# A change to a kernel

A Trainium2 kernel in raw Bass. Each change is traced through the code before it is run; then its result is given, and at the end why.

## The inputs

From the reference program:

~~~python
kernel_name = 'mk_hybrid_d1_jaxref_r8_2bd4e3'
~~~

The reference program's inputs, by name, type and shape:

~~~text
L0_attn_a_x: float32 [4, 512, 256]
L0_attn_a_w_qkv: float32 [256, 768]
L0_attn_a_b_qkv: float32 [768]
L0_attn_a_pool_q: float32 [4, 256]
L0_attn_a_w_lm_qkv: float32 [256, 768]
L0_attn_a_b_lm_qkv: float32 [768]
L0_attn_a_w_lm_out: float32 [256, 256]
L0_attn_a_b_lm_out: float32 [256]
L0_attn_a_w_l2t_q: float32 [256, 256]
L0_attn_a_b_l2t_q: float32 [256]
L0_attn_a_w_l2t_out: float32 [256, 256]
L0_attn_a_b_l2t_out: float32 [256]
L0_attn_a_w_lm_kv: float32 [256, 512]
L0_attn_a_b_lm_kv: float32 [512]
L0_attn_a_w_out: float32 [256, 256]
L0_attn_a_b_out: float32 [256]
L0_attn_a_w_gate: float32 [256, 32]
L0_attn_a_b_gate: float32 [32]
L0_attn_b_weight_qkv: float32 [384, 256]
L0_attn_b_weight_proj: float32 [256, 256]
L0_ffn_wg: float32 [8, 256]
L0_ffn_sh_gate: float32 [512, 256]
L0_ffn_sh_up: float32 [512, 256]
L0_ffn_sh_down: float32 [256, 512]
L0_ffn_ex_gate: float32 [8, 512, 256]
L0_ffn_ex_up: float32 [8, 512, 256]
L0_ffn_ex_down: float32 [8, 256, 512]
~~~

## The kernel

This version passes the check below. Parts that the changes do not touch are left out, as marked.

~~~python
from contextlib import ExitStack
import numpy as np
import concourse.bass as bass
from concourse import mybir
F32 = mybir.dt.float32
BF16 = mybir.dt.bfloat16
I32 = mybir.dt.int32
U32 = mybir.dt.uint32
ALU = mybir.AluOpType
ACT = mybir.ActivationFunctionType
AX = mybir.AxisListType
P = 128
B, L, D = 4, 512, 256
T = L // P
NT = B * T
KC = D // P
LN_EPS = 1e-5
# ... lines 18 to 30 left out
SEQ, BATCH = B, L
# ... lines 32 to 35 left out
E, TOPK, FF = 8, 2, 512
NW = E + 1
# ... lines 38 to 44 stand in the diff
    f = np.float32
    inv = (f(1.0) / f(10000.0) ** (np.arange(0, DH, 2, dtype=f) / f(DH))).astype(f)
# ... lines 47 to 87 left out
    tab["tilestart"] = np.broadcast_to(np.arange(ROUTED) * float(P), (P, ROUTED))
# ... lines 89 to 105 left out
def build(nc, x_d, const_d, table_d, wa_d, pq_d, ba_d, ra_d, wb_d, pb_d, wg_d, we_d, out_d):
    with ExitStack() as ctx:
        x = ctx.enter_context(nc.sbuf_tensor("x", [P, NT, D], F32))
# ... lines 109 to 119 stand in the diff
def table(stage, name, rows=slice(0, P)):
    off, n = TABLE_AT[name]
    return stage[rows, off:off + n]
def attention_a(nc, x, cst, mean, rstd, bank, x_d, const_d, table_d, wa_d, pq_d, ba_d, ra_d, slots_x):
    with ExitStack() as ctx:
        def sb(name, shape, dt=F32):
            return ctx.enter_context(nc.sbuf_tensor(name, shape, dt))
        def sem(name):
            return ctx.enter_context(nc.semaphore(name))
# ... lines 129 to 141 left out
        st6 = sb("st6", [P, NT, 6])
        mv = sb("mv", [P, NT, 2])
        newton = sb("newton", [P, 2, NT])
        xn = sb("xn", [P, T, D])
# ... lines 146 to 188 left out
        stage = kd[:, :, :, :, :].rearrange("p a b c d -> p (a b c d)").bitcast(F32)
# ... lines 190 to 210 left out
        ident = const(cst, "ident")
# ... lines 212 to 222 left out
        def _(sp):
            xv = x_d.rearrange("b (t p) d -> b p t d", p=P)
            for b in range(B):
                sp.dma_start(x[:, b * T:(b + 1) * T, :], xv[b]).then_inc(d_x[b], 16)
                if b == 0:
                    sp.dma_start(cst[:, :], const_d).then_inc(d_w, 16)
                    sp.dma_start(stage[:, 0:TABLE.shape[1]], table_d).then_inc(d_w, 16)
                    sp.dma_start(rb[:, :], ra_d).then_inc(d_w, 16)
                    sp.dma_start(ba[:, :], ba_d).then_inc(d_w, 16)
# ... lines 232 to 238 stand in the diff
        def _(pool):
            pool.memset(zero[:, :], 0.0).then_inc(c_zero, 1)
# ... lines 241 to 245 left out
            with pool.Fori(0, B) as b:
                pool.wait_ge(batch_open, b + 1)
                for t in range(T):
                    pool.wait_ge(xn_ready, b * T + t + 1)
# ... lines 250 to 404 left out
                def step(ins):
                    count[0] += 1
                    link(ins, b, PER, count[0])
# ... lines 408 to 610 left out
        def _(pe):
            def mm(out, lhs, rhs, start=True, stop=True):
                return pe.matmul(out, lhs, rhs, start=start, stop=stop, skip_group_check=True)
            pe.wait_ge(d_w, 96)
            pe.wait_ge(c_cast, 9)
            with pe.Fori(0, B) as b:
# ... lines 617 to 772 left out
                def turn(t, hf):
                    pe.wait_ge(d_w, 96)
                    if hf == 0:
                        pe.wait_ge(r_ready, b * T + t + 1)
                    if 2 * t + hf >= 1:
                        pe.wait_ge(ol_ready, b * 16 + 2 * (2 * t + hf))
                    for j in range(4):
                        ins = pe.transpose(bank[6][0:S, j * P:(j + 1) * P], r_sb[:, 4 * hf + j, :], ident)
                    ins.then_inc(r_t, 1)
# ... lines 782 to 854 left out
                for t in range(T):
# ... lines 856 to 860 left out
                    for k in range(KC):
# ... lines 862 to 868 stand in the diff
        def sem(name):
            return ctx.enter_context(nc.semaphore(name))
        wh = sb("wh", [P, 3 * NW, WCOL], BF16)
        wl = sb("wl", [P, 3 * NW, WCOL], BF16)
        stage = sb("stage", [P, 3, WCOL])
# ... lines 874 to 882 stand in the diff
        prob = sb("prob", [P, NT, E])
        key = sb("key", [P, NT, E])
        eq = sb("eq", [P, NT, E])
        pick = sb("pick", [P, 2, NT, E])
        pickb = sb("pickb", [P, NT, E], BF16)
        trib = sb("trib", [P, P], BF16)
        onesb = sb("onesb", [P, P], BF16)
        best = sb("best", [P, 8, NT])
        seg = sb("seg", [P, 4, E])
# ... lines 892 to 896 left out
        weight = sb("weight", [P, 2, NT])
        xs = sb("xs", [P, 2, D])
# ... lines 899 to 904 left out
        ysb = work[:, 4 * FF:4 * FF + 2 * D].rearrange("p (a n) -> p a n", a=2)
# ... lines 906 to 933 stand in the diff
        sstat = sb("sstat", [P, 3, SEQ, NH])
        block = ctx.enter_context(nc.Block())
        def pair(s, t=0):
# ... lines 937 to 942 stand in the diff
            sp.dma_start(wb[:, :, :], wb_d).then_inc(d_b, 16)
# ... lines 944 to 949 stand in the diff
            BEHIND = 5
# ... lines 951 to 1006 stand in the diff
                sp.dma_start(out_v[b], x[:, b * T:(b + 1) * T, :]).then_inc(done, 16)
            sp.wait_ge(done, 16 * B)
        @block.gpsimd
        def _(pool):
            for m in range(3):
# ... lines 1012 to 1055 stand in the diff
                    act.activation(xh[:, par, :, :].rearrange("p k c -> p (k c)"), bank[X][:, 0:D],
                                   ACT.Copy).then_inc(xh_ready, 1)
                def gates(j, par):
                    act.wait_ge(gu, n0 + j + 1)
                    act.activation(sg[:, par, :], bank[G[par]][:, :], ACT.Silu).then_inc(sg_ready, 1)
                def h_high(j, par):
                    act.wait_ge(h_t, n0 + j + 1)
                    act.activation(hTh[:, par, :, :].rearrange("p c t -> p (c t)"), bank[HT][:, :],
# ... lines 1064 to 1114 stand in the diff
                    for s in range(SEQ):
                        n = c * SEQ + s
                        act.wait_ge(b_ot, n + 1)
                        if n >= 2:
# ... lines 1119 to 1124 stand in the diff
        @block.vector
        def _(dve):
            steps = [0]
            def step(ins):
# ... lines 1129 to 1181 stand in the diff
                step(dve.tensor_reduce(tiles, wv, AX.X, ALU.add))
                bv = wide[:, 0:E * E].rearrange("p (e f) -> p e f", e=E)
                step(dve.tensor_tensor(bv, tiles.unsqueeze(1).broadcast_to([P, E, E]),
# ... lines 1185 to 1194 stand in the diff
                tv = wide[:, :].rearrange("p (j e) -> p j e", e=E)
                step(dve.tensor_tensor(tv, starts.unsqueeze(2).broadcast_to([P, ROUTED, E]),
                                       end.unsqueeze(1).broadcast_to([P, ROUTED, E]), ALU.is_ge))
                step(dve.tensor_reduce(etab_f[:, :], tv, AX.X, ALU.add))
                step(dve.tensor_scalar(etab_f[:, :], etab_f[:, :], float(E - 1), 1.0, ALU.min, ALU.add))
                step(dve.tensor_scalar(etab[:, NT:TILES], etab_f[:, :], 3.0, None, ALU.mult))
# ... lines 1201 to 1218 stand in the diff
                    dve.tensor_tensor(xl[:, par, :, :].rearrange("p k c -> p (k c)"), bank[X][:, 0:D],
                                      xh[:, par, :, :].rearrange("p k c -> p (k c)"), ALU.subtract)\
                       .then_inc(xl_ready, 1)
                def hidden(j, par):
                    dve.wait_ge(sg_ready, n0 + j + 1)
                    dve.tensor_tensor(hh[:, par, :], bank[U[par]][:, :], sg[:, par, :], ALU.mult).then_inc(h_ready, 1)
                def h_low(j, par):
                    dve.wait_ge(hTh_ready, n0 + j + 1)
# ... lines 1227 to 1239 stand in the diff
                            dve.tensor_copy(wh[:, bass.ds(3 * i + m, 1), :], stage[:, m:m + 1, :]).then_inc(w_hi, 1)
                    for par in range(2):
# ... lines 1242 to 1280 stand in the diff
                        for t in range(s + 1):
# ... lines 1282 to 1287 stand in the diff
                    for s in range(SEQ):
                        own = sc[:, pair(s):pair(s) + s + 1, :]
# ... lines 1290 to 1302 left out
                    for s in range(SEQ):
                        for t in range(s + 1):
# ... lines 1305 to 1307 left out
                            dve.tensor_tensor(prod[:, pair(s, t), :].rearrange("p (g r d) -> p g r d", g=NKV, r=4),
                                              vv, pp, ALU.mult).then_inc(b_mul, 1)
# ... lines 1310 to 1317 left out
                    for s in range(SEQ):
                        n = c * SEQ + s
# ... lines 1320 to 1359 stand in the diff
                        pe.wait_ge(xl_ready, n0 + j)
                    pe.wait_ge(xs_in[par], 16 * (layer * PER[par] + (nth if nth is not None else j // 2) + 1))
# ... lines 1362 to 1369 left out
                def gate_up(j, par, e, waits=True):
                    pe.wait_ge(xl_ready, n0 + j + 1)
                    if waits:
                        pe.wait_ge(h_ready, n0 + j - 1)
                    outs = (bank[G[par]][:, :], bank[U[par]][:, :])
                    for k in range(KC):
                        for m in range(2):
                            mm(outs[m], xh[:, par, k, :], weights(e, 0, m, k, FF), k == 0, False)
                            mm(outs[m], xh[:, par, k, :], weights(e, 1, m, k, FF), False, False)
# ... lines 1379 to 1388 stand in the diff
                        ins = mm(bank[Y][:, 0:D], hTl[:, par, c, :], weights(e, 0, 2, c, D), False, c == FC - 1)
                    ins.then_inc(y_ps, 1)
                def turn_hidden(j, par):
                    pe.wait_ge(h_ready, n0 + j + 1)
# ... lines 1393 to 1395 left out
                def expert(j):
                    return pe.snap(pe.value_load(etab[0:1, bass.ds(j, 1)], min_val=0, max_val=3 * E))
                rows_in(0, 0, waits=False)
                rows_in(1, 1)
                pe.wait_ge(w_lo, 3)
# ... lines 1401 to 1420 stand in the diff
                down(j - 2, 0, expert(j - 2))
                turn_hidden(j - 1, 1)
                down(j - 1, 1, expert(j - 1))
                turn_hidden(j, 0)
# ... lines 1425 to 1433 stand in the diff
                            pe.wait_ge(b_q, n - 1)
# ... lines 1435 to 1441 stand in the diff
                        project(c + 1)
                    for s in range(SEQ):
# ... lines 1444 to 1452 left out
                        if n >= 2:
                            pe.wait_ge(b_x, n - 1)
# ... lines 1455 to 1460 left out
def kernel(**inputs):
# ... lines 1462 to 1473 left out
    cols = [bk, bk[swap], bq, bq[swap], blm[0:D], blm[D:2 * D], a["attn_a_b_lm_out"], a["attn_a_b_l2t_q"],
# ... lines 1475 to 1485 left out
    wg = chunks(a["ffn_wg"].T)
# ... lines 1487 to 1498 left out
~~~

## The check

Each version is built for the chip and then run in the instruction-level simulator with its race detector on. The run must end, and the outputs must be finite and agree with the reference within bounds. A version can fail by a data race, a semaphore race, a deadlock, NaN or inf, wrong values, a read of memory that it has not written, or a refusal by the build. The simulator fills memory that was never written with NaN and refuses most reads of bytes that still belong to an earlier tile. The race detector takes semaphore waits and drains, with what follows from them, as order. Queue order serves between TensorE's matmuls and transposes, except in the row-tile case below; on another engine it does not order a compute instruction's write after an earlier compute instruction's read, whatever the distance. It also counts as data races, when nothing orders them, two engines on one PSUM bank and 32-partition quadrant, reads included; two matmuls from different row tiles of one tiling mode into one bank and quadrant; and two Pool instructions in which different Q7 cores both read or both write the same 16 partitions, the cores being counted from each operand's start partition. A wait on an engine's compute instruction covers its earlier compute instructions. Most reads of SBUF or PSUM bytes last written under another tensor's name are refused, padding included.

## Change 1, to the kernel above

~~~diff
--- before.py
+++ after.py
@@ -38,7 +38,7 @@
 FC = FF // P
 ROUTED = (NT * P * TOPK - E) // P + E
 TILES = NT + ROUTED
-SLOTS = TILES * P
+SLOTS = ROUTED * P
 WCOL = KC * FF
 def constants():
     p = np.arange(P)
@@ -109,11 +109,12 @@
         cst = ctx.enter_context(nc.sbuf_tensor("cst", [P, CONST.shape[1]], F32))
         mean = ctx.enter_context(nc.sbuf_tensor("mean", [P, NT], F32))
         rstd = ctx.enter_context(nc.sbuf_tensor("rstd", [P, NT], F32))
+        rows_s = nc.dram_tensor("rows_s", (NT * P, D), F32, kind="Internal").ap()
         slots_x = nc.dram_tensor("slots_x", (SLOTS, D), F32, kind="Internal").ap()
         slots_y = nc.dram_tensor("slots_y", (SLOTS, D), F32, kind="Internal").ap()
         banks = [ctx.enter_context(nc.psum_tensor(f"bank{i}", [P, 512], F32)) for i in range(8)]
         attention_a(nc, x, cst, mean, rstd, banks, x_d, const_d, table_d, wa_d, pq_d, ba_d, ra_d, slots_x)
-        experts_and_attention_b(nc, x, cst, mean, rstd, banks, wb_d, pb_d, wg_d, we_d, slots_x, slots_y, out_d)
+        experts_and_attention_b(nc, x, cst, mean, rstd, banks, wb_d, pb_d, wg_d, we_d, rows_s, slots_x, slots_y, out_d)
 def const(cst, name, rows=slice(0, P)):
     off, n = CONST_AT[name]
     return cst[rows, off:off + n]
@@ -232,7 +233,7 @@
                     sp.dma_start(pq[:, :, :], pq_d).then_inc(d_w, 16)
                     sp.dma_start(w[:, :, :], wa_d).then_inc(d_w, 16)
             sp.wait_ge(c_zero, 1)
-            sp.dma_start(slots_x[NT * P:SLOTS, :].rearrange("(j p) d -> p j d", p=P),
+            sp.dma_start(slots_x.rearrange("(j p) d -> p j d", p=P),
                          zero[:, :].unsqueeze(1).broadcast_to([P, ROUTED, D])).then_inc(x_in, 16)
             sp.wait_ge(x_in, 16)
         @block.gpsimd
@@ -862,7 +863,7 @@
                         ins = mm(bank[4 + t][:, D:2 * D], oT[:, t % 2, k, :], wcol("out", k), k == 0, k == KC - 1)
                     ins.then_inc(y_ps, 1)
 DVE_LINKS_A = 31
-def experts_and_attention_b(nc, x, cst, mean, rstd, bank, wb_d, pb_d, wg_d, we_d, slots_x, slots_y, out_d):
+def experts_and_attention_b(nc, x, cst, mean, rstd, bank, wb_d, pb_d, wg_d, we_d, rows_s, slots_x, slots_y, out_d):
     with ExitStack() as ctx:
         def sb(name, shape, dt=F32):
             return ctx.enter_context(nc.sbuf_tensor(name, shape, dt))
@@ -874,9 +875,11 @@
         wb = sb("wb", [P, KC, QKVB])
         pb = sb("pb", [P, KC, D])
         wg = sb("wg", [P, KC, E])
-        st6 = sb("st6b", [P, NT, 6])
-        mv = sb("mvb", [P, NT, 2])
-        var = sb("var", [P, NT])
+        st6 = sb("st6b", [P, 2 * NT, 6])
+        mv = sb("mvb", [P, 2 * NT, 2])
+        var = sb("var", [P, 2 * NT])
+        mean = sb("meanb", [P, 2 * NT])
+        rstd = sb("rstdb", [P, 2 * NT])
         xn = sb("xnb", [P, NT, D])
         xT = sb("xTb", [P, 2, KC, P])
         oT = sb("oTb", [P, 2, KC, P])
@@ -906,28 +909,28 @@
         hTh = sb("hTh", [P, 2, FC, P], BF16)
         hTl = sb("hTl", [P, 2, FC, P], BF16)
         RING = 4
-        gat = sb("gat", [P, 3, RING, D])
+        gat = sb("gat", [P, 2, RING, D])
         d_stage = [sem(f"d_stage{m}") for m in range(3)]
         y_out = [sem("y_out_even"), sem("y_out_odd")]
         g_in = [sem(f"g_in{r}") for r in range(RING)]
-        s_in = [sem(f"s_in{r}") for r in range(RING)]
         PER = ((TILES + 1) // 2, TILES // 2)
-        d_b, w_hi, w_lo, casts = sem("d_b"), sem("w_hi"), sem("w_lo"), sem("casts")
-        (bstat, bvar, bstd, brs, xn_ready, xn_t, xT_ready, logits, r_sub, r_exp, r_step, pick_ready, ranks, slot_ready,
+        STORED = ((ROUTED + 1) // 2, ROUTED // 2)
+        d_b, shared_added, w_hi, w_lo, casts = sem("d_b"), sem("shared_added"), sem("w_hi"), sem("w_lo"), sem("casts")
+        (bstat, bvar, bstd, brs, xn_t, xT_ready, logits, r_sub, r_exp, r_step, pick_ready, ranks, slot_ready,
          xn_out, scattered) = [sem(n) for n in (
-             "bstat bvar bstd brs bxn_ready bxn_t bxT_ready logits r_sub r_exp r_step pick_ready ranks slot_ready "
+             "bstat bvar bstd brs bxn_t bxT_ready logits r_sub r_exp r_step pick_ready ranks slot_ready "
              "xn_out scattered").split()]
         (xs_t, xh_ready, xl_ready, gu, sg_ready, h_ready, h_t, hTh_ready, hTl_ready, y_ps, y_ready,
          combined) = [sem(n) for n in (
              "xs_t xh_ready xl_ready gu sg_ready h_ready h_t hTh_ready hTl_ready by_ps by_ready "
              "combined").split()]
+        xn_ready = [sem(f"bxn_ready{i}") for i in range(3)]
         xs_in = [sem("xs_in_even"), sem("xs_in_odd")]
         (b_qkv, b_q, b_mul, b_sub, b_exp, b_p, b_o, b_ot, b_oT, b_y, b_x, b_step, b_pool) = [sem(n) for n in (
             "b_qkv b_q b_mul b_sub b_exp b_p b_o b_ot b_oT b_y b_x b_step b_pool").split()]
-        done = sem("done")
+        done, brs_r = sem("done"), sem("brs_r")
         ident = const(cst, "ident")
         X, G, U, HT, Y = 0, (1, 2), (3, 4), 5, 6
-        FULL = NT * P
         qkv = stage[:, :, :].rearrange("p a b -> p (a b)").rearrange("p (c s n) -> p c s n", c=2, s=SEQ)
         prod = work[:, :].rearrange("p (a n) -> p a n", a=NPAIR)
         sc = sb("scb", [P, NPAIR, NH])
@@ -937,6 +940,8 @@
             return s * (s + 1) // 2 + t
         def tile_b(n):
             return (n % SEQ) * T + n // SEQ
+        def tile_moe(layer, n):
+            return n if layer == 0 else tile_b(n)
         @block.sync
         def _(sp):
             sp.dma_start(wg[:, :, :], wg_d).then_inc(d_b, 16)
@@ -944,6 +949,7 @@
             sp.dma_start(pb[:, :, :], pb_d).then_inc(d_b, 16)
             for m in range(3):
                 sp.dma_start(stage[:, m, :], we_d[0, m]).then_inc(d_stage[m], 16)
+            shared_rows = rows_s.rearrange("(j p) d -> j p d", p=P)
             rows_x = slots_x.rearrange("(j p) d -> j p d", p=P)
             rows_y = slots_y.rearrange("(j p) d -> j p d", p=P)
             we_v = we_d.rearrange("e m p n -> (e m) p n")
@@ -951,56 +957,46 @@
             assert E == NT // 2
             for layer in range(2):
                 first = layer == 0
-                for t in range(NT):
-                    sp.wait_ge(xn_ready, layer * 2 * NT + t + 1)
-                    sp.dma_start(rows_x[t], xn[:, t, :]).then_inc(xn_out, 16)
+                for n in range(NT):
+                    t = tile_moe(layer, n)
+                    sp.wait_ge(xn_ready[2 * layer], n + 1)
+                    sp.dma_start(shared_rows[t], xn[:, t, :]).then_inc(xn_out, 16)
                 sp.wait_ge(xn_out, (layer + 1) * 16 * NT)
-                def load(j, par):
-                    sp.dma_start(xs[:, par, :], rows_x[j]).then_inc(xs_in[par], 16)
+                def load(j, par, routed):
+                    sp.dma_start(xs[:, par, :], rows_x[j - NT] if routed else shared_rows[j]).then_inc(xs_in[par], 16)
                 def store(j, par):
-                    sp.wait_ge(y_ready, layer * TILES + j + 1)
-                    sp.dma_start(rows_y[j], ysb[:, par, :]).then_inc(y_out[par], 16)
+                    sp.wait_ge(y_ready, layer * ROUTED + j - NT + 1)
+                    sp.dma_start(rows_y[j - NT], ysb[:, par, :]).then_inc(y_out[par], 16)
                 for par in range(2):
                     if layer:
                         sp.wait_ge(xs_t, layer * TILES)
-                    load(par, par)
-                def tiles_of(i):
+                    load(par, par, False)
+                def tiles_of(i, routed):
                     for par in range(2):
                         sp.wait_ge(xs_t, layer * TILES + 2 * i + par - 1)
-                        load(2 * i + par, par)
-                        if not isinstance(i, int) or 2 * i + par >= BEHIND:
+                        load(2 * i + par, par, routed)
+                        if routed and (not isinstance(i, int) or 2 * i + par - BEHIND >= NT):
                             store(2 * i + par - BEHIND, 1 - par)
                 def weights_of(e):
                     for m in range(3):
                         sp.wait_ge(w_hi, 3 * e - 2 + m)
                         sp.wait_ge(w_lo, 3 * e - 2 + m)
                         sp.dma_start(stage[:, m, :], we_v[3 * e + m]).then_inc(d_stage[m], 16)
-                for i in (1, 2):
-                    tiles_of(i)
-                    if first:
-                        weights_of(i)
-                with sp.Fori(3, NT // 2) as i:
-                    tiles_of(i)
+                with sp.Fori(1, NT // 2) as i:
+                    tiles_of(i, False)
                     if first:
                         weights_of(i)
                 if first:
                     weights_of(E)
                 sp.wait_ge(scattered, (layer + 1) * 32 * NT)
-                with sp.Fori(NT // 2, TILES // 2) as i:
-                    tiles_of(i)
+                for i in range(NT // 2, NT // 2 + 3):
+                    tiles_of(i, True)
+                with sp.Fori(NT // 2 + 3, TILES // 2) as i:
+                    tiles_of(i, True)
                 sp.wait_ge(xs_t, layer * TILES + TILES - 2)
-                load(TILES - 1, 0)
+                load(TILES - 1, 0, True)
                 for j in range(TILES - 1 - BEHIND, TILES):
                     store(j, j % 2)
-                for t in range(NT):
-                    if t == 0:
-                        for par in range(2):
-                            sp.wait_ge(y_out[par], (layer + 1) * 16 * PER[par])
-                    if t >= RING:
-                        sp.wait_ge(combined, layer * NT + t - RING + 1)
-                    elif layer:
-                        sp.wait_ge(combined, layer * NT)
-                    sp.dma_start(gat[:, 2, t % RING, :], rows_y[t]).then_inc(s_in[t % RING], 16)
             out_v = out_d.rearrange("b (t p) d -> b p t d", p=P)
             for b in range(B):
                 sp.wait_ge(combined, NT + (b + 1) * T)
@@ -1012,44 +1008,47 @@
                 pool.wait_ge(w_hi, m + 1)
                 pool.tensor_tensor(wl[:, m, :], stage[:, m, :], wh[:, m, :], ALU.subtract).then_inc(w_lo, 1)
             for layer in range(2):
-                pool.wait_ge(slot_ready, layer + 1)
-                pool.wait_ge(xn_ready, layer * 2 * NT + NT)
-                for t in range(NT):
+                def scatter(t):
                     for k in range(2):
                         pool.indirect_dma_start(slots_x, bass.IndirectOffsetOnAxis(ap=slot_i[:, k, t:t + 1], axis=0),
                                                 xn[:, t, :], None).then_inc(scattered, 16)
-                if layer == 0:
-                    with pool.Fori(1, NW) as e:
+                for e in range(1, NW):
+                    if layer == 0:
                         for m in range(3):
                             pool.wait_ge(w_hi, 3 * e + m + 1)
-                            pool.tensor_tensor(wl[:, bass.ds(3 * e + m, 1), :], stage[:, m:m + 1, :],
-                                               wh[:, bass.ds(3 * e + m, 1), :], ALU.subtract).then_inc(w_lo, 1)
+                            pool.tensor_tensor(wl[:, 3 * e + m, :], stage[:, m, :], wh[:, 3 * e + m, :],
+                                               ALU.subtract).then_inc(w_lo, 1)
+                    if e == 1:
+                        pool.wait_ge(slot_ready, layer + 1)
+                        pool.wait_ge(xn_ready[2 * layer], NT)
+                    for t in range(3 * (e - 1), min(3 * e, NT)):
+                        scatter(t)
                 for par in range(2):
-                    pool.wait_ge(y_out[par], (layer + 1) * 16 * PER[par])
-                for t in range(NT):
-                    if t >= RING:
-                        pool.wait_ge(combined, layer * NT + t - RING + 1)
+                    pool.wait_ge(y_out[par], (layer + 1) * 16 * STORED[par])
+                for n in range(NT):
+                    t = tile_b(n) if layer == 0 else n
+                    if n >= RING:
+                        pool.wait_ge(combined, layer * NT + n - RING + 1)
                     for k in range(2):
-                        pool.indirect_dma_start(gat[:, k, t % RING, :], None, slots_y,
+                        pool.indirect_dma_start(gat[:, k, n % RING, :], None, slots_y,
                                                 bass.IndirectOffsetOnAxis(ap=slot_i[:, k, t:t + 1], axis=0))\
-                            .then_inc(g_in[t % RING], 16)
+                            .then_inc(g_in[n % RING], 16)
         @block.scalar
         def _(act):
             act.activation(trib[:, :], const(cst, "tri"), ACT.Copy).then_inc(casts, 1)
             act.activation(onesb[:, :], const(cst, "ones"), ACT.Copy).then_inc(casts, 1)
-            def std(n):
+            def std(n, cols=slice(0, NT)):
                 act.wait_ge(bvar, n + 1)
-                act.activation(var[:, :], var[:, :], ACT.Sqrt).then_inc(bstd, 1)
+                act.activation(var[:, cols], var[:, cols], ACT.Sqrt).then_inc(bstd, 1)
             def turned(n0):
                 for t in range(NT):
                     act.wait_ge(xn_t, n0 + t + 1)
                     act.activation(xT[:, t % 2, :, :].rearrange("p k c -> p (k c)"), bank[t % 2][:, 0:D],
                                    ACT.Copy).then_inc(xT_ready, 1)
             def moe(layer):
-                std(2 * layer)
+                if layer == 0:
+                    std(0)
                 turned(layer * 2 * NT)
-                act.wait_ge(r_sub, layer + 1)
-                act.activation(prob[:, :, :], prob[:, :, :], ACT.Exp).then_inc(r_exp, 1)
                 n0 = layer * TILES
                 def x_high(j, par):
                     act.wait_ge(xs_t, n0 + j + 1)
@@ -1064,51 +1063,57 @@
                                    ACT.Copy).then_inc(hTh_ready, 1)
                 def rows_out(j, par, nth):
                     act.wait_ge(y_ps, n0 + j + 1)
-                    if not isinstance(nth, int) or layer * PER[par] + nth:
-                        act.wait_ge(y_out[par], 16 * (layer * PER[par] + nth))
+                    if not isinstance(nth, int) or layer * STORED[par] + nth:
+                        act.wait_ge(y_out[par], 16 * (layer * STORED[par] + nth))
                     act.activation(ysb[:, par, :], bank[Y][:, 0:D], ACT.Copy).then_inc(y_ready, 1)
                 x_high(0, 0)
                 x_high(1, 1)
+                act.wait_ge(r_sub, layer + 1)
+                act.activation(prob[:, :, :], prob[:, :, :], ACT.Exp).then_inc(r_exp, 1)
                 gates(0, 0)
                 x_high(2, 0)
                 gates(1, 1)
                 h_high(0, 0)
-                def pair_of_tiles(i):
+                def pair_of_tiles(i, out):
                     for par in range(2):
                         j = 2 * i + par
                         x_high(j + 1, 1 - par)
-                        rows_out(j - 2, par, i - 1)
+                        if out:
+                            rows_out(j - 2, par, i - 1 - NT // 2)
                         gates(j, par)
                         h_high(j - 1, 1 - par)
-                pair_of_tiles(1)
-                with act.Fori(2, TILES // 2) as i:
-                    pair_of_tiles(i)
-                j = TILES - 1
-                rows_out(j - 2, 0, j // 2 - 1)
+                with act.Fori(1, NT // 2 + 1) as i:
+                    pair_of_tiles(i, False)
+                pair_of_tiles(NT // 2 + 1, True)
+                with act.Fori(NT // 2 + 2, TILES // 2) as i:
+                    pair_of_tiles(i, True)
+                j, last = TILES - 1, ROUTED // 2
+                rows_out(j - 2, 0, last - 1)
                 gates(j, 0)
                 h_high(j - 1, 1)
-                rows_out(j - 1, 1, j // 2 - 1)
+                rows_out(j - 1, 1, last - 1)
                 h_high(j, 0)
-                rows_out(j, 0, j // 2)
+                rows_out(j, 0, last)
             def attention_b():
-                std(1)
                 def turned_b(n):
                     act.wait_ge(xn_t, NT + n + 1)
                     act.activation(xT[:, n % 2, :, :].rearrange("p k c -> p (k c)"), bank[n % 2][:, 0:D],
                                    ACT.Copy).then_inc(xT_ready, 1)
                 def qkv_rows(c):
+                    turned_b(c * SEQ)
                     for s in range(SEQ):
                         n = c * SEQ + s
-                        if n + 1 < NT:
+                        if s + 1 < SEQ:
                             turned_b(n + 1)
                         act.wait_ge(b_qkv, n + 1)
                         if s == 0 and c >= 2:
                             act.wait_ge(b_mul, 2 * (c - 1) * NPAIR)
                         act.activation(qkv[:, c % 2, s, :], bank[2 + n % 2][:, 0:QKVB], ACT.Copy).then_inc(b_q, 1)
-                turned_b(0)
+                std(1, slice(0, SEQ))
                 qkv_rows(0)
                 for c in range(T):
                     if c + 1 < T:
+                        std(2 * c + 2, slice((c + 1) * SEQ, (c + 2) * SEQ))
                         qkv_rows(c + 1)
                     act.wait_ge(b_sub, c + 1)
                     act.activation(sc[:, :, :], sc[:, :, :], ACT.Exp, scale=SCALE_B).then_inc(b_exp, 1)
@@ -1119,6 +1124,10 @@
                             act.wait_ge(b_y, n - 1)
                         act.activation(oT[:, n % 2, :, :].rearrange("p k c -> p (k c)"), bank[4 + n % 2][:, 0:D],
                                        ACT.Copy).then_inc(b_oT, 1)
+                    if c + 1 < T:
+                        std(2 * c + 3, slice(NT + c * SEQ, NT + (c + 1) * SEQ))
+                    else:
+                        std(2 * T, slice(NT + c * SEQ, NT + (c + 1) * SEQ))
             moe(0)
             attention_b()
             moe(1)
@@ -1129,53 +1138,62 @@
                 steps[0] += 1
                 ins.then_inc(r_step, 1)
                 dve.wait_ge(r_step, steps[0])
-            def statistics(n, ready):
-                for t in range(NT):
-                    ready(t)
-                    dve.bn_stats(st6[:, t, :], x[:, t, :]).then_inc(bstat, 1)
-                for t in range(NT):
-                    dve.wait_ge(bstat, n * 2 * NT + t + 1)
-                    dve.bn_aggr(mv[:, t, :], st6[:, t, :]).then_inc(bstat, 1)
-                dve.wait_ge(bstat, (n + 1) * 2 * NT)
-                dve.tensor_copy(mean[:, :], mv[:, :, 0]).then_inc(brs, 1)
-                dve.tensor_scalar(var[:, :], mv[:, :, 1], LN_EPS, None, ALU.add).then_inc(bvar, 1)
-                dve.wait_ge(bstd, n + 1)
-                dve.reciprocal(rstd[:, :], var[:, :]).then_inc(brs, 1)
-                dve.wait_ge(brs, 2 * n + 2)
-            def normalised(t):
-                dve.tensor_scalar(xn[:, t, :], x[:, t, :], mean[:, t:t + 1], rstd[:, t:t + 1], ALU.subtract,
-                                  ALU.mult).then_inc(xn_ready, 1)
-            def router(layer):
+            stats = [0, 0]
+            def row_statistics(col, tile):
+                stats[0] += 1
+                dve.bn_stats(st6[:, col, :], x[:, tile, :]).then_inc(bstat, 1)
+            def variances(cols):
+                dve.wait_ge(bstat, stats[0])
+                for col in cols:
+                    stats[0] += 1
+                    dve.bn_aggr(mv[:, col, :], st6[:, col, :]).then_inc(bstat, 1)
+                dve.wait_ge(bstat, stats[0])
+                sl = slice(cols[0], cols[-1] + 1)
+                dve.tensor_copy(mean[:, sl], mv[:, sl, 0]).then_inc(brs, 1)
+                dve.tensor_scalar(var[:, sl], mv[:, sl, 1], LN_EPS, None, ALU.add).then_inc(bvar, 1)
+            def normalised(cols, tiles, which):
+                sl = slice(cols[0], cols[-1] + 1)
+                stats[1] += 1
+                dve.wait_ge(bstd, stats[1])
+                dve.wait_ge(brs, stats[1])
+                dve.reciprocal(rstd[:, sl], var[:, sl]).then_inc(brs_r, 1)
+                dve.wait_ge(brs_r, stats[1])
+                for col, tile in zip(cols, tiles):
+                    dve.tensor_scalar(xn[:, tile, :], x[:, tile, :], mean[:, col:col + 1], rstd[:, col:col + 1],
+                                      ALU.subtract, ALU.mult).then_inc(xn_ready[which], 1)
+            lg = bank[7][:, 0:NT * E].rearrange("p (t e) -> p t e", e=E)
+            rk = bank[7][:, P:P + (NT + 1) * E].rearrange("p (t e) -> p t e", e=E)
+            cnt, tiles, base, end = (seg[:, i, :] for i in range(4))
+            starts = const(cst, "tilestart")
+            def over(a):
+                return a.unsqueeze(2).broadcast_to([P, NT, E])
+            def router_probabilities(layer):
                 dve.wait_ge(logits, layer + 1)
-                lg = bank[7][:, 0:NT * E].rearrange("p (t e) -> p t e", e=E)
-                def over(a):
-                    return a.unsqueeze(2).broadcast_to([P, NT, E])
                 step(dve.tensor_reduce(best[:, 0, :], lg, AX.X, ALU.max))
                 dve.tensor_tensor(prob[:, :, :], lg, over(best[:, 0, :]), ALU.subtract).then_inc(r_sub, 1)
                 dve.wait_ge(r_exp, layer + 1)
                 step(dve.tensor_reduce(best[:, 1, :], prob[:, :, :], AX.X, ALU.add))
                 step(dve.reciprocal(best[:, 2, :], best[:, 1, :]))
                 step(dve.tensor_tensor(prob[:, :, :], prob[:, :, :], over(best[:, 2, :]), ALU.mult))
+                router_pick(0)
+                step(dve.scalar_tensor_tensor(prob[:, :, :], pick[:, 0, :, :], -2.0, prob[:, :, :], ALU.mult, ALU.add))
+            def router_pick(k):
                 iota = const(cst, "iota8").unsqueeze(1).broadcast_to([P, NT, E])
-                for k in range(2):
-                    step(dve.tensor_reduce(best[:, 3 + k, :], prob[:, :, :], AX.X, ALU.max))
-                    step(dve.tensor_tensor(eq[:, :, :], prob[:, :, :], over(best[:, 3 + k, :]), ALU.is_equal))
-                    step(dve.scalar_tensor_tensor(key[:, :, :], eq[:, :, :], float(-E), iota, ALU.mult, ALU.add))
-                    step(dve.tensor_reduce(best[:, 5, :], key[:, :, :], AX.X, ALU.min))
-                    step(dve.tensor_tensor(pick[:, k, :, :], key[:, :, :], over(best[:, 5, :]), ALU.is_equal))
-                    if k == 0:
-                        step(dve.scalar_tensor_tensor(prob[:, :, :], pick[:, 0, :, :], -2.0, prob[:, :, :],
-                                                      ALU.mult, ALU.add))
+                step(dve.tensor_reduce(best[:, 3 + k, :], prob[:, :, :], AX.X, ALU.max))
+                step(dve.tensor_tensor(eq[:, :, :], prob[:, :, :], over(best[:, 3 + k, :]), ALU.is_equal))
+                step(dve.scalar_tensor_tensor(key[:, :, :], eq[:, :, :], float(-E), iota, ALU.mult, ALU.add))
+                step(dve.tensor_reduce(best[:, 5, :], key[:, :, :], AX.X, ALU.min))
+                step(dve.tensor_tensor(pick[:, k, :, :], key[:, :, :], over(best[:, 5, :]), ALU.is_equal))
+            def router_weights(layer):
+                router_pick(1)
                 dve.tensor_tensor(pickb[:, :, :], pick[:, 0, :, :], pick[:, 1, :, :], ALU.add).then_inc(pick_ready, 1)
                 step(dve.tensor_tensor(best[:, 6, :], best[:, 3, :], best[:, 4, :], ALU.add))
                 step(dve.reciprocal(best[:, 7, :], best[:, 6, :]))
                 for k in range(2):
                     step(dve.tensor_tensor(weight[:, k, :], best[:, 3 + k, :], best[:, 7, :], ALU.mult))
+            def router_bases(layer):
                 dve.wait_ge(ranks, layer + 1)
-                rk = bank[7][:, P:P + (NT + 1) * E].rearrange("p (t e) -> p t e", e=E)
-                cnt, tiles, base, end = (seg[:, i, :] for i in range(4))
                 step(dve.tensor_copy(cnt, rk[:, NT, :]))
-                starts = const(cst, "tilestart")
                 wv = wide[:, 0:E * NT].rearrange("p (e j) -> p e j", e=E)
                 step(dve.tensor_tensor(wv, cnt.unsqueeze(2).broadcast_to([P, E, NT]),
                                        starts[:, 0:NT].unsqueeze(1).broadcast_to([P, E, NT]), ALU.is_gt))
@@ -1185,10 +1203,11 @@
                                        const(cst, "tri8").rearrange("p (e f) -> p e f", e=E), ALU.mult))
                 step(dve.tensor_reduce(base, bv, AX.X, ALU.add))
                 step(dve.tensor_tensor(end, base, tiles, ALU.add))
-                step(dve.tensor_scalar(base, base, float(P), float(FULL), ALU.mult, ALU.add))
+                step(dve.tensor_scalar(base, base, float(P), None, ALU.mult))
                 step(dve.tensor_scalar(end, end, float(P), None, ALU.mult))
                 step(dve.tensor_tensor(eq[:, :, :], rk[:, 0:NT, :], base.unsqueeze(1).broadcast_to([P, NT, E]),
                                        ALU.add))
+            def router_slots(layer):
                 for k in range(2):
                     step(dve.tensor_tensor(key[:, :, :], eq[:, :, :], pick[:, k, :, :], ALU.mult))
                     step(dve.tensor_reduce(slot_f[:, k, :], key[:, :, :], AX.X, ALU.add))
@@ -1201,18 +1220,14 @@
                 dve.tensor_copy(slot_i[:, :, :], slot_f[:, :, :]).then_inc(slot_ready, 1)
             def moe(layer):
                 if layer == 0:
-                    statistics(0, lambda t: None)
-                else:
-                    dve.wait_ge(b_x, NT)
-                    statistics(2, lambda t: None)
-                for t in range(NT):
-                    normalised(t)
-                if layer == 0:
+                    for t in range(NT):
+                        row_statistics(t, t)
+                    variances(range(NT))
+                    normalised(range(NT), range(NT), 0)
                     step(dve.memset(etab[:, 0:NT], 0))
                     for m in range(3):
                         dve.wait_ge(d_stage[m], 16)
                         dve.tensor_copy(wh[:, m, :], stage[:, m, :]).then_inc(w_hi, 1)
-                router(layer)
                 n0 = layer * TILES
                 def x_low(j, par):
                     dve.wait_ge(xh_ready, n0 + j + 1)
@@ -1227,13 +1242,22 @@
                     dve.tensor_tensor(hTl[:, par, :, :].rearrange("p c t -> p (c t)"), bank[HT][:, :],
                                       hTh[:, par, :, :].rearrange("p c t -> p (c t)"), ALU.subtract)\
                        .then_inc(hTl_ready, 1)
+                def add_shared(j):
+                    dve.wait_ge(y_ps, n0 + j + 1)
+                    if isinstance(j, int):
+                        tile, out = x[:, j, :], bank[Y][:, 0:D]
+                    else:
+                        tile, out = x[:, bass.ds(j, 1), :], bank[Y][:, 0:D].unsqueeze(1)
+                    dve.tensor_tensor(tile, out, tile, ALU.add).then_inc(shared_added, 1)
                 x_low(0, 0)
                 x_low(1, 1)
+                router_probabilities(layer)
                 hidden(0, 0)
                 x_low(2, 0)
+                router_weights(layer)
                 hidden(1, 1)
                 h_low(0, 0)
-                def pair_of_tiles(i, split):
+                def pair_of_tiles(i, split, shared, routing=False):
                     if split:
                         for m in range(3):
                             dve.wait_ge(d_stage[m], 16 * i + 16)
@@ -1242,39 +1266,47 @@
                         j = 2 * i + par
                         x_low(j + 1, 1 - par)
                         hidden(j, par)
+                        if shared:
+                            add_shared(j - 2)
                         h_low(j - 1, 1 - par)
-                if layer == 0:
-                    with dve.Fori(1, NW) as i:
-                        pair_of_tiles(i, True)
-                    with dve.Fori(NW, TILES // 2) as i:
-                        pair_of_tiles(i, False)
-                else:
-                    with dve.Fori(1, TILES // 2) as i:
-                        pair_of_tiles(i, False)
+                        if routing:
+                            (router_bases, router_slots)[par](layer)
+                pair_of_tiles(1, layer == 0, True, routing=True)
+                with dve.Fori(2, NT // 2 + 1) as i:
+                    pair_of_tiles(i, layer == 0, True)
+                with dve.Fori(NT // 2 + 1, TILES // 2) as i:
+                    pair_of_tiles(i, False, False)
                 j = TILES - 1
                 hidden(j, 0)
                 h_low(j - 1, 1)
                 h_low(j, 0)
-                for t in range(NT):
-                    nth = layer * (NT // RING) + t // RING + 1
-                    dve.wait_ge(g_in[t % RING], 32 * nth)
-                    dve.wait_ge(s_in[t % RING], 16 * nth)
-                    step(dve.tensor_tensor(x[:, t, :], gat[:, 2, t % RING, :], x[:, t, :], ALU.add))
-                    for k in range(2):
-                        ins = dve.scalar_tensor_tensor(x[:, t, :], gat[:, k, t % RING, :], weight[:, k, t:t + 1],
-                                                       x[:, t, :], ALU.mult, ALU.add)
-                        if k == 0:
-                            step(ins)
-                    ins.then_inc(combined, 1)
+            def combine(layer, n, t):
+                dve.wait_ge(g_in[n % RING], 32 * (layer * (NT // RING) + n // RING + 1))
+                for k in range(2):
+                    ins = dve.scalar_tensor_tensor(x[:, t, :], gat[:, k, n % RING, :], weight[:, k, t:t + 1],
+                                                   x[:, t, :], ALU.mult, ALU.add)
+                    if k == 0:
+                        step(ins)
+                ins.then_inc(combined, 1)
             def attention_b():
-                def ready(t):
-                    dve.wait_ge(combined, t + 1)
-                statistics(1, ready)
-                for n in range(NT):
-                    normalised(tile_b(n))
+                def columns(c, half):
+                    return range(half * NT + c * SEQ, half * NT + (c + 1) * SEQ)
+                def chunk_tiles(c):
+                    return [tile_b(c * SEQ + s) for s in range(SEQ)]
+                def combine_chunk(c):
+                    for s in range(SEQ):
+                        combine(0, c * SEQ + s, tile_b(c * SEQ + s))
+                    for s in range(SEQ):
+                        dve.wait_ge(combined, c * SEQ + s + 1)
+                        row_statistics(c * SEQ + s, tile_b(c * SEQ + s))
+                    variances(columns(c, 0))
+                combine_chunk(0)
+                normalised(columns(0, 0), chunk_tiles(0), 1)
                 def head(a):
                     return a.rearrange("p (g n) -> p g n", g=NKV)
                 for c in range(T):
+                    if c + 1 < T:
+                        combine_chunk(c + 1)
                     dve.wait_ge(b_q, (c + 1) * SEQ)
                     for s in range(SEQ):
                         q = head(qkv[:, c % 2, s, :])[:, :, 0:64].rearrange("p g (r d) -> p g r d", d=HD)
@@ -1282,6 +1314,10 @@
                             k = head(qkv[:, c % 2, t, :])[:, :, 64:80].unsqueeze(2).broadcast_to([P, NKV, 4, HD])
                             dve.tensor_tensor(prod[:, pair(s, t), :].rearrange("p (g r d) -> p g r d", g=NKV, r=4),
                                               q, k, ALU.mult).then_inc(b_mul, 1)
+                    if c:
+                        normalised(columns(c - 1, 1), chunk_tiles(c - 1), 2)
+                    if c + 1 < T:
+                        normalised(columns(c + 1, 0), chunk_tiles(c + 1), 1)
                     dve.wait_ge(b_mul, (2 * c + 1) * NPAIR)
                     step(dve.tensor_reduce(sc[:, :, :].rearrange("p a h -> p (a h)"),
                                            prod[:, :, :].rearrange("p a (h d) -> p (a h) d", d=HD), AX.X, ALU.add))
@@ -1320,40 +1356,49 @@
                         dve.wait_ge(b_y, n + 1)
                         dve.tensor_tensor(x[:, s * T + c, :], bank[6 + n % 2][:, 0:D], x[:, s * T + c, :],
                                           ALU.add).then_inc(b_x, 1)
+                    for s in range(SEQ):
+                        dve.wait_ge(b_x, c * SEQ + s + 1)
+                        row_statistics(NT + c * SEQ + s, s * T + c)
+                    variances(columns(c, 1))
+                normalised(columns(T - 1, 1), chunk_tiles(T - 1), 2)
             moe(0)
             attention_b()
             moe(1)
+            for t in range(NT):
+                combine(1, t, t)
         @block.tensor
         def _(pe):
             def mm(out, lhs, rhs, start=True, stop=True):
                 return pe.matmul(out, lhs, rhs, start=start, stop=stop, skip_group_check=True)
-            def turn(n0, t, tile=None):
-                pe.wait_ge(xn_ready, n0 + t + 1)
+            def turn(n0, t, tile):
+                pe.wait_ge(xn_ready[n0 // NT], t + 1)
                 if n0 + t >= 2:
                     pe.wait_ge(xT_ready, n0 + t - 1)
                 for k in range(KC):
                     ins = pe.transpose(bank[t % 2][:, k * P:(k + 1) * P],
-                                       xn[:, t if tile is None else tile, k * P:(k + 1) * P], ident)
+                                       xn[:, tile, k * P:(k + 1) * P], ident)
                 ins.then_inc(xn_t, 1)
             pe.wait_ge(d_b, 48)
             pe.wait_ge(casts, 2)
             def moe(layer):
                 t0 = layer * 2 * NT
-                turn(t0, 0)
-                for t in range(NT):
-                    if t + 1 < NT:
-                        turn(t0, t + 1)
-                    pe.wait_ge(xT_ready, t0 + t + 1)
+                turn(t0, 0, tile_moe(layer, 0))
+                for n in range(NT):
+                    if n + 1 < NT:
+                        turn(t0, n + 1, tile_moe(layer, n + 1))
+                    pe.wait_ge(xT_ready, t0 + n + 1)
+                    t = tile_moe(layer, n)
                     for k in range(KC):
-                        ins = mm(bank[7][:, t * E:(t + 1) * E], xT[:, t % 2, k, :], wg[:, k, :], k == 0, k == KC - 1)
+                        ins = mm(bank[7][:, t * E:(t + 1) * E], xT[:, n % 2, k, :], wg[:, k, :], k == 0, k == KC - 1)
                 ins.then_inc(logits, 1)
-                pe.wait_ge(pick_ready, layer + 1)
-                mm(bank[7][:, P:P + NT * E], trib[:, :], pickb[:, :, :].rearrange("p t e -> p (t e)"), True, False)
-                for s in range(1, NT + 1):
-                    n = (NT + 1 - s) * E
-                    ins = mm(bank[7][:, P + s * E:P + s * E + n], onesb[:, :],
-                             pickb[:, :, :].rearrange("p t e -> p (t e)")[:, 0:n], False, s == NT)
-                ins.then_inc(ranks, 1)
+                def rank():
+                    pe.wait_ge(pick_ready, layer + 1)
+                    mm(bank[7][:, P:P + NT * E], trib[:, :], pickb[:, :, :].rearrange("p t e -> p (t e)"), True, False)
+                    for s in range(1, NT + 1):
+                        n = (NT + 1 - s) * E
+                        ins = mm(bank[7][:, P + s * E:P + s * E + n], onesb[:, :],
+                                 pickb[:, :, :].rearrange("p t e -> p (t e)")[:, 0:n], False, s == NT)
+                    ins.then_inc(ranks, 1)
                 n0 = layer * TILES
                 def rows_in(j, par, waits=True, nth=None):
                     if waits:
@@ -1379,10 +1424,13 @@
                         for m in range(2):
                             ins = mm(outs[m], xl[:, par, k, :], weights(e, 0, m, k, FF), False, k == KC - 1)
                     ins.then_inc(gu, 1)
-                def down(j, par, e, waits=True):
+                def down(j, par, e, shared=False):
                     pe.wait_ge(hTl_ready, n0 + j + 1)
-                    if waits:
-                        pe.wait_ge(y_ready, n0 + j)
+                    if not isinstance(j, int) or layer or j > 0:
+                        if shared or isinstance(j, int) and j == NT:
+                            pe.wait_ge(shared_added, layer * NT + j)
+                        else:
+                            pe.wait_ge(y_ready, layer * ROUTED + j - NT)
                     for c in range(FC):
                         mm(bank[Y][:, 0:D], hTh[:, par, c, :], weights(e, 0, 2, c, D), c == 0, False)
                         mm(bank[Y][:, 0:D], hTh[:, par, c, :], weights(e, 1, 2, c, D), False, False)
@@ -1401,20 +1449,23 @@
                 gate_up(0, 0, 0, waits=False)
                 rows_in(2, 0)
                 gate_up(1, 1, 0, waits=False)
+                rank()
                 turn_hidden(0, 0)
-                def pair_of_tiles(i, shared):
+                def pair_of_tiles(i, shared, shared_down=False):
                     for par in range(2):
                         j = 2 * i + par
                         rows_in(j + 1, 1 - par, nth=i + par)
                         gate_up(j, par, 0 if shared else expert(j))
-                        down(j - 2, par, 0 if shared else expert(j - 2), waits=not isinstance(j, int) or j > 2 or layer > 0)
+                        down(j - 2, par, 0 if shared_down else expert(j - 2), shared_down)
                         turn_hidden(j - 1, 1 - par)
-                pair_of_tiles(1, True)
+                pair_of_tiles(1, True, True)
                 with pe.Fori(2, NT // 2) as i:
-                    pair_of_tiles(i, True)
+                    pair_of_tiles(i, True, True)
                 pe.wait_ge(w_lo, 3 * NW)
                 pe.wait_ge(slot_ready, layer + 1)
-                with pe.Fori(NT // 2, TILES // 2) as i:
+                pair_of_tiles(NT // 2, False, True)
+                pair_of_tiles(NT // 2 + 1, False)
+                with pe.Fori(NT // 2 + 2, TILES // 2) as i:
                     pair_of_tiles(i, False)
                 j = TILES - 1
                 gate_up(j, 0, expert(j))
@@ -1425,9 +1476,10 @@
                 down(j, 0, expert(j))
             def attention_b():
                 def project(c):
+                    turn(NT, c * SEQ, tile_b(c * SEQ))
                     for s in range(SEQ):
                         n = c * SEQ + s
-                        if n + 1 < NT:
+                        if s + 1 < SEQ:
                             turn(NT, n + 1, tile_b(n + 1))
                         pe.wait_ge(xT_ready, NT + n + 1)
                         if n >= 2:
@@ -1435,7 +1487,6 @@
                         for k in range(KC):
                             ins = mm(bank[2 + n % 2][:, 0:QKVB], xT[:, n % 2, k, :], wb[:, k, :], k == 0, k == KC - 1)
                         ins.then_inc(b_qkv, 1)
-                turn(NT, 0, tile_b(0))
                 project(0)
                 for c in range(T):
                     if c + 1 < T:
~~~

### Trace

1. Hunks in order.
- SLOTS becomes ROUTED*P. ROUTED = 4088//128 + 8 = 39, TILES = 55, SLOTS = 4992. New DRAM `rows_s`, 2048 rows; the zero fill covers all of slots_x.
- st6, mv, var widen to 32 columns; new `meanb`, `rstdb`; `gat` loses a plane; `s_in` goes; STORED = (20, 19); new `shared_added`, `brs_r`, three `xn_ready`.
- SP stores xn to rows_s, loads shared tiles from it, routed tiles from slots_x, and stores only routed outputs.
- Pool scatters inside the expert loop and gathers in tile_b order for layer 0.
- ACT: std per column range, Exp moved, rows_out only for routed tiles.
- DVE: statistics and normalisation per chunk, router split in four, `add_shared`, `combine`.
- PE: turn, rank, down and project reordered.

2. Names and space. The 15 targets match the 15 names in the `bstat bvar ...` string. gat shrinks 4096 B per partition; the widened statistics and two new tensors add under 1 KiB. Space falls.

3. SP counts. Tiles 0, 1 load first; `Fori(1, NT // 2)` loads 2..15. Unrolled i = 8, 9, 10 load 16..21; the store condition gives j-5 = 11..16, so only store(16, 0) issues, with `y_ready >= 1`. The loop 11..26 stores 17..48; the tail loads 54 and stores 49..54. That is 39 stores, 20 even and 19 odd, equal to STORED. Layer 1 thresholds add 39.

4. Do ACT's waits agree? rows_out(16, 0, nth=0) at i = 9 waits nothing in layer 0 and 16*20 in layer 1. At i = 26, tiles 50 and 51 use nth 17. The tail has 52 with 18, 53 with 18, 54 with 19: the number of earlier stores of each parity. It agrees.

5. Bank 6 (Y). Can PE overwrite it before DVE adds? down(j) for j below 16 waits `shared_added >= layer*16 + j`, the count after add_shared(j-1). down(16) in static pair 9 takes the `j == NT` arm, 16 or 32. down(17) waits y_ready 1 or 40; the loop from 10 continues from down(18), y_ready 2. DVE pairs 1..8 give j-2 = 0..15. Each add waits `y_ps >= n0 + j + 1`. Layer 1 down(0) waits a total already reached, but its data depend on chunk normalisations after the b_x reads. Closed.

6. Is add_shared legal and ordered? It reads one PSUM input and x; the loop form is [P,1,D] on both operands. It overwrites x[:, j], which `normalised` read earlier on the same engine, and DVE queue order does not serve there. But `dve.wait_ge(logits, ...)` follows PE's turns, which waited all 16 of `xn_ready[2*layer]`. Ordered.

7. Startup cycle? ACT: x_high(0), x_high(1), wait r_sub, Exp, gates(0). DVE: x_low(0), x_low(1), probabilities (r_sub, then waits r_exp), hidden(0), x_low(2), weights, hidden(1), h_low(0). PE: logits, rows 0 and 1, gate_up(0), rows 2, gate_up(1), rank, turn_hidden(0). rank waits pick_ready, issued before hidden(1). router_bases waits ranks in pair 1, already queued. No cycle.

8. Scatter against weight staging. Pool e = 1 subtracts weights 3..5, then waits slot_ready, which DVE raises at the end of pair 1. SP's weights_of(2) needs w_lo 4..6, posted before that wait. Later e scatter three tiles each; tile 15 goes at e = 6. DVE pair 8 needs d_stage 144, loaded by weights_of(8), needing w_hi and w_lo up to 24 from pair 7. SP then waits scattered 512 and loads 16; PE needs that at the end of pair 7, and pair 7's start on DVE does not. Moves on.

9. Statistics numbering. Variances: V1 first layer, V2 chunk 0, V3 chunk 1, V4 chunk 0 second half, V5, V6, V7, V8, V9. Normalisations: N1, N2 chunk 0; c = 0: N3 chunk 1; c = 1: N4 (chunk 0, second half), N5 (chunk 2); c = 2: N6, N7; c = 3: N8; after, N9. Each N waits bstd and brs at its own number and uses that V's columns. ACT: std(0), std(1), then 2c+2 and 2c+3, lastly std(8) on columns 28..31. The same columns and order.

10. Attention cycle? ACT at c = 0 waits bvar 3, raised by combine_chunk(1) at DVE's loop start; DVE's b_q 4 comes from qkv_rows(0), before it. qkv_rows(1) needs N3, which DVE issues before waiting for the Exp. At c = 1, N4 needs std(3), at ACT's end of c = 0, whose V4 follows b_x 1..4. Advances.

11. xn overwrites. N2 follows the gathers, which follow the y_out totals, after SP's scattered and xn_out waits, so all layer-0 readers finished. N4 overwrites chunk 0 after DVE's `dve.wait_ge(b_y, n + 1)` for n = 0 to 3 at c = 0, which follows its turns and PE's transposes of the attention rows written there. Column buffers reuse 0..15 after the bstat, brs_r and bstd waits.

12. Bank 7 at the start of moe(1). PE can turn chunk 0 early since `xn_ready[2]` reaches 4 during c = 1. Could logits for n = 0 enter bank 7 while DVE still reads n = 15? The matmul waits `xT_ready >= 33`; ACT's copy for it comes after std(8), which waits bvar 9; V9 follows `dve.wait_ge(b_x, 16)`. DVE's reads are over. rank rewrites the bank only after pick_ready, behind the lg reads.

13. Gathers. Ring slot n%4 is refilled after `combined >= layer*16 + n - 3`; g_in waits 32 per pair, so both DMAs have fully landed, as the Trainium skill's DMA page asks of 16 per DMA. Pool's order n, tile_b(n) equals DVE's in layer 0; layer 1 uses t on both.

14. DRAM values. base loses FULL, so slots run from 0; rows_x[j-16] and rows_y[j-16] match, and etab's starts were already relative. All 39 slot tiles are zeroed; layer 1's padding keeps finite old rows that are never gathered. Layer 1's rows_s writes follow loads confirmed by xs_t.

15. `wide` is defined in left-out lines; whether it overlaps another buffer is not shown, and the forecast does not rest on it.

16. No fault follows from the printed lines. The riskiest access is the early logits write into bank 7 in moe(1); `act.wait_ge(bvar, n + 1)` in std(8), ahead of the turned copies, closes it. The forecast is a pass, with the unseen `wide` as the main doubt.

Verdict before the run: it passes the check (chance of passing: 80 in 100).

### Result

The version passed the check.

## Why change 1 passed

A near version deadlocked:

~~~text
DeadlockException: Deadlock detected!
simulate(): machine quiescent with 27 timeline(s) still parked — deadlock:
  core 0 I-2151: parked on SemWait { wait: SyncWait { sync_type: semaphore, id: 230, ant_name: Some("bxn_ready2"), wait_mode: sem_ge_imm, wait_value: Some(1), wait_reg: None }, receive_overhead_ns: 0 }
  core 0 I-2539: parked on SemWait { wait: SyncWait { sync_type: semaphore, id: 227, ant_name: Some("combined"), wait_mode: sem_ge_imm, wait_value: Some(9), wait_reg: None }, receive_overhead_ns: 8 }
[cut]
~~~

From that version to this one:

~~~diff
--- before.py
+++ after.py
@@ -1101,7 +1101,8 @@
                                    ACT.Copy).then_inc(xT_ready, 1)
                 def qkv_rows(c):
+                    turned_b(c * SEQ)
                     for s in range(SEQ):
                         n = c * SEQ + s
-                        if n + 1 < NT:
+                        if s + 1 < SEQ:
                             turned_b(n + 1)
                         act.wait_ge(b_qkv, n + 1)
@@ -1110,5 +1111,4 @@
                         act.activation(qkv[:, c % 2, s, :], bank[2 + n % 2][:, 0:QKVB], ACT.Copy).then_inc(b_q, 1)
                 std(1, slice(0, SEQ))
-                turned_b(0)
                 qkv_rows(0)
                 for c in range(T):
@@ -1477,7 +1477,8 @@
             def attention_b():
                 def project(c):
+                    turn(NT, c * SEQ, tile_b(c * SEQ))
                     for s in range(SEQ):
                         n = c * SEQ + s
-                        if n + 1 < NT:
+                        if s + 1 < SEQ:
                             turn(NT, n + 1, tile_b(n + 1))
                         pe.wait_ge(xT_ready, NT + n + 1)
@@ -1487,5 +1488,4 @@
                             ins = mm(bank[2 + n % 2][:, 0:QKVB], xT[:, n % 2, k, :], wb[:, k, :], k == 0, k == KC - 1)
                         ins.then_inc(b_qkv, 1)
-                turn(NT, 0, tile_b(0))
                 project(0)
                 for c in range(T):
~~~

The likeliest break is a wait cycle, because xn is now normalised chunk by chunk. DVE issues `normalised(columns(1, 0), ...)` only after `dve.wait_ge(b_q, (c + 1) * SEQ)`, which is b_q >= 4 at c = 0. So project(0) and qkv_rows(0) must finish with tiles n = 0 to 3 alone. `if s + 1 < SEQ` keeps them there; `turn(NT, c * SEQ, ...)` and `turned_b(c * SEQ)` move the fifth turn to chunk 1.

The near version kept `if n + 1 < NT`. At n = 3, PE would wait for xn_ready[1] >= 5. ACT would wait in turned_b(4) before the copy that raises b_q to 4. DVE would wait for that b_q before the normalisation that raises xn_ready[1] past 4: a cycle.

The message is cut and prints victims only. `bxn_ready2` at 1 is likely SP waiting for layer 1's first row. `combined` at 9 is likely Pool's gather n = 12, so DVE had combined eight tiles, chunks 0 and 1, and stopped next at b_q. That fits. The order of the waits on each engine is read from the code, not from the message.

The old kernel was safe with the same lookahead because all sixteen tiles were normalised before its chunk loop.

On a chip. No chip run of this version is shown, and a pass in the simulator leaves that open.

The trace in hindsight. The forecast was right. Step 10 met the deciding place but closed it thinly: "DVE's b_q 4 comes from qkv_rows(0), before it" does not show that qkv_rows(0) and project(0) need only tiles 0 to 3. The line `if s + 1 < SEQ` on ACT and PE shows it, and the trace never quotes it. Step 16 names bank 7 as the riskiest access; `bvar` 9 does close that one, but the near run broke elsewhere. Recounted and right: 39 stores split 20 and 19, y_ready 1 and 40, shared_added 16 and 32, nine variances, xT_ready 33. The pass settles for the simulator step 15's doubt about `wide`, which rested on left-out lines.

To carry over. When a whole-array stage is split into chunks, check each consumer's one-ahead prefetch at the chunk's last trip: it must not need the next chunk if that chunk is produced only after this chunk's result is awaited.
